# A change to a kernel

A Trainium2 kernel in raw Bass. Each change is traced through the code before it is run; then its result is given, and at the end why.

## The inputs

From the reference program:

~~~python
kernel_name = 'mk_adaln_d1_jaxref_r8_c516b9'
~~~

The reference program's inputs, by name, type and shape:

~~~text
L0_attn_x: float32 [2, 512, 256]
L0_attn_in_proj_w: float32 [1288, 256]
L0_attn_conv_w: float32 [768, 1, 4]
L0_attn_conv_b: float32 [768]
L0_attn_A_log: float32 [8]
L0_attn_D: float32 [8]
L0_attn_dt_bias: float32 [8]
L0_attn_norm_w: float32 [512]
L0_attn_out_proj_w: float32 [256, 512]
L0_ffn_Wg: float32 [256, 8]
L0_ffn_W1: float32 [8, 256, 352]
L0_ffn_W3: float32 [8, 256, 352]
L0_ffn_W2: float32 [8, 352, 256]
L0_ffn_sw1: float32 [256, 352]
L0_ffn_sw3: float32 [256, 352]
L0_ffn_sw2: float32 [352, 256]
L0_c: float32 [2, 256]
L0_wmod: float32 [256, 1536]
~~~

## The kernel

This version passes the check below. Parts that the changes do not touch are left out, as marked.

~~~python
from contextlib import ExitStack
import concourse.bass as bass
from concourse import mybir
P = 128
D = 256
KD = D // P
NB = 2
L = 512
NT = NB * L // P
TB = L // P
DI = 512
MD = DI // P
NH = 8
HD = DI // NH
NS = 128
Q = 64
NQ = P // Q
TAPS = 4
MC = MD + 2
DPROJ = 2 * DI + 2 * NS + NH
NE = 8
EB = 4
CAP = NB * L // NE
HID = 352
JH = 3
HJ = [0, P, HID - P]
DUP = HJ[1] + P - HJ[2]
EPS = 1e-5
C_CW = 0
C_CB = C_CW + MC * TAPS
C_NW = C_CB + MC
C_D = C_NW + MD
C_AL = C_D + MD
C_DB = C_AL + NH
C_C = C_DB + NH
C_WG = C_C + KD * NB
NPACK = C_WG + KD * NE
SA, CA, GA, SB, CB, GB = range(6)
def build(nc, x, in_w, out_w, pack, wmod, w1, w3, w2, sw1, sw3, sw2, out):
    f32, f32r, bf16, i32 = mybir.dt.float32, mybir.dt.float32r, mybir.dt.bfloat16, mybir.dt.int32
    ALU, ACT, AX = mybir.AluOpType, mybir.ActivationFunctionType, mybir.AxisListType
    mod_rows = nc.dram_tensor("mod_rows", (NB, 4, D), f32, kind="Internal").ap()
    xd = nc.dram_tensor("xd", (NE * CAP + NB * L, D), f32, kind="Internal").ap()
    oe = nc.dram_tensor("oe", (NE * CAP, D), f32, kind="Internal").ap()
    with ExitStack() as ctx:
        def sb(name, shape, dt=f32):
            return ctx.enter_context(nc.sbuf_tensor(name, shape, dt))
        def sem(name):
            return ctx.enter_context(nc.semaphore(name))
        ident = sb("ident", [P, P])
# ... lines 51 to 69 left out
        ew1 = sb("ew1", [P, EB, KD, HID])
        ew3 = sb("ew3", [P, EB, KD, HID])
        ew2 = sb("ew2", [P, EB, JH, D])
# ... lines 73 to 91 left out
        NDT = NT * NH
# ... lines 93 to 120 left out
        flat = sb("flat", [P, NT])
        dlt = sb("dlt", [P, NT])
        dest = sb("dest", [P, NT], i32)
        src = sb("src", [P, NT], i32)
        ex = sb("ex", [P, NT, NE])
        es = sb("es", [P, NT])
        gate = sb("gate", [P, NT])
        sg = acc
        shact = wm_flat.rearrange("p (j n) -> p j n", j=JH)
        eact = sb("eact", [P, 2, JH, P])
        xg = zs[:, 0:2, :].rearrange("p m (e d) -> p (m e) d", d=D)
        oes = zs[:, 2:4, :].rearrange("p m (e d) -> p (m e) d", d=D)
        gath = xcT[:, 0:2, :].rearrange("p m (t d) -> p (m t) d", d=D)
        res = xcT[:, 2:4, :].rearrange("p m (t d) -> p (m t) d", d=D)
        with ExitStack() as mixer:
            def sb_mixer(name, shape):
                return mixer.enter_context(nc.sbuf_tensor(name, shape, f32))
            win = sb_mixer("win", [P, KD, DPROJ])
            wo = sb_mixer("wo", [P, MD, D])
# ... lines 140 to 153 left out
            gside, gtest = (m[0:NB, :, :, :].rearrange("b r m n -> b (r m n)")
                            .rearrange("b (u s d) -> b u s d", u=2, s=2) for m in (yg, sq))
        w1h, w1r = sb("w1h", [P, 2, KD, HID], f32r), sb("w1r", [P, 2, KD, HID], f32r)
        w3h, w3r = sb("w3h", [P, 2, KD, HID], f32r), sb("w3r", [P, 2, KD, HID], f32r)
        w2h, w2r = sb("w2h", [P, 2, JH, D], f32r), sb("w2r", [P, 2, JH, D], f32r)
        xdh, xdr = sb("xdh", [P, 2, KD, P], f32r), sb("xdr", [P, 2, KD, P], f32r)
        acth, actr = sb("acth", [P, 2, JH, P], f32r), sb("actr", [P, 2, JH, P], f32r)
        bank = [ctx.enter_context(nc.psum_tensor(f"bank{i}", [P, 512], f32))[:, :] for i in range(8)]
        SEG, ST, X, BG, YD, YOFF, YT, MISC = range(8)
        proj_bank = [2, 3, 4, 5]
        mc_ps = bank[6][:, 0:2 * NB * KD]
        dt_ps = bank[7][:, 0:NDT]
        out_ps = bank[MISC][:, 0:D]
        small_ps = bank[YT][:, 0:(2 + NQ) * TB * NH]
        ssq_ps = bank[MISC][:, 352:352 + NT]
        lg_ps = bank[BG][:, 4 * P - NT * NE:4 * P]
        pos_ps = bank[YD][:, 0:NT * NE]
        b_ps = bank[BG][:, 0:P]
        g_ps = bank[BG][:, P:P + Q]
        h2T_ps = bank[BG][:, P + Q:P + Q + D]
        up_bank = [(0, 1), (5, 6)]
        down_bank = [3, 4]
        xdT_bank = [X, MISC]
        sd_bank = [0, 1, 5, 6]
        s_pack, s_x = sem("pack_in"), [sem(f"x{t}_in") for t in range(NT)]
        s_wma, s_wmb = sem("wmod_a_in"), sem("wmod_b_in")
        s_winx, s_winz = sem("winx_in"), sem("winz_in")
        s_wo, s_shw, s_sh2 = sem("wo_in"), sem("shared_up_in"), sem("shared_down_in")
        s_ew = [sem(f"expert{e}_in") for e in range(NE)]
        s_rowout, s_rowin = sem("mod_rows_out"), sem("mod_rows_in")
        s_zeroed, s_scat, s_xg = sem("xd_zeroed"), sem("scattered"), [sem(f"slots{q}_in") for q in range(NE // 2)]
        s_oeout, s_gath, s_out = sem("expert_out"), [sem(f"gathered{t}") for t in range(NT)], sem("stored")
        s_pc, s_const = sem("pool_chain"), sem("constants")
        s_mrow, s_rstd, s_expa, s_en = sem("mod_rows_sb"), sem("rstd"), sem("exp_a"), sem("exp_neg")
        s_al, s_xdd, s_sdec, s_yg = sem("a_masked"), sem("x_decayed"), sem("state_decayed"), sem("y_gated")
        s_rr, s_rstd2, s_shg, s_pad = sem("rrms"), sem("rstd2"), sem("shared_gated"), sem("w2_pads")
        s_sc, s_hT, s_tap, s_xc, s_zs = sem("silu_c"), sem("hT"), sem("first_tap"), sem("conv_silu"), sem("z_silu")
        s_mraw, s_dec, s_l, s_btok = sem("mod_rows_raw"), sem("decays"), sem("decay_matrix"), sem("b_tokens")
        s_sq, s_h2T = sem("y_squared"), sem("h2T")
        s_sg, s_ex = sem("up_silu"), sem("gate_exp")
        s_xdh, s_wh, s_ah = sem("slots_high"), sem("up_weights_high"), sem("act_high")
        s_xdr, s_wr, s_w2, s_ar = sem("slots_rest"), sem("up_weights_rest"), sem("down_weights_split"), sem("act_rest")
        s_vc = sem("vector_chain")
        s_ve, s_xn, s_mcol, s_conv = sem("variance"), sem("x_normed"), sem("mod_cols"), sem("conv_done")
        s_nabs, s_dt, s_wog = sem("neg_abs"), sem("time_steps"), sem("wo_gated")
        s_m, s_xdt, s_gm = sem("m_matrix"), sem("x_dt"), sem("g_masked")
        s_yoffe, s_y, s_st = sem("yoff_scaled"), sem("y_sum"), sem("states")
        s_sqs, s_cent = sem("squares_summed"), sem("x_centred")
        s_ydx, s_rv, s_x1, s_ve2, s_h2 = sem("y_plus_dx"), sem("mean_square"), sem("x1"), sem("variance2"), sem("h2_rows")
        s_sh, s_oh, s_dest, s_gate = sem("logits_shifted"), sem("one_hot"), sem("slots"), sem("gates")
        s_pre = sem("shared_added")
        s_act, s_oes, s_fin = sem("up_act"), sem("expert_rows"), sem("final_rows")
        p_mc, p_mt, p_hT, p_dt, p_proj = sem("p_mod_cols"), sem("p_mod_rows"), sem("p_hT"), sem("p_dt"), sem("p_proj")
        p_small, p_xtok, p_bg, p_seg = sem("p_small"), sem("p_x_tokens"), sem("p_b_g"), sem("p_seg")
        p_yd, p_yoff, p_st, p_yT, p_ssq, p_out = sem("p_y_diag"), sem("p_y_off"), sem("p_state"), sem("p_yT"), sem("p_sum_squares"), sem("p_out")
        p_h2T, p_lg, p_pos = sem("p_h2T"), sem("p_logits"), sem("p_positions")
        p_up, p_xdT, p_dn, p_sd = sem("p_up"), sem("p_slots_T"), sem("p_down"), sem("p_shared_down")
        block = ctx.enter_context(nc.Block())
        def tok(c):
            return slice(c * P, (c + 1) * P)
        def seq(b):
            return slice(b * L, (b + 1) * L)
        def decays_before(c, q):
            return NQ * c + q + 1 - (c // TB + 1)
        PROJ = [0, 1, MC, 2, 3, MC + 1, 4, 5, MC + 2, MC + 3]
        NPROJ = MC + MD
        def place(b, q):
            return b * NPROJ + PROJ.index(q)
        UPS = [("shared", b, j) for b in range(NB) for j in range(JH)] + [("expert", e, 0) for e in range(NE)]
        NSH = NB * JH
        @block.sync
        def _(sp):
# ... lines 226 to 245 left out
            sp.dma_start(shw2[:, 0:2, :], sw2[0:2 * P, :].rearrange("(j p) n -> p j n", p=P)).then_inc(s_sh2, 16)
            sp.dma_start(shw2[DUP:P, 2, :], sw2[2 * P:HID, :]).then_inc(s_sh2, 16)
            sp.wait_ge(s_const, 1)
            for e in range(NE):
                sp.dma_start(xd[e * CAP:(e + 1) * CAP, :], zero[:, :]).then_inc(s_zeroed, 16)
            sp.wait_ge(s_pad, 1)
            def load_expert(e):
                q = e % EB
                if e >= EB:
                    sp.wait_ge(s_wr, e - EB + 1)
                    sp.wait_ge(s_w2, e - EB + 1)
                sp.dma_start(ew1[:, q, :, :], w1[e].rearrange("(k p) n -> p k n", p=P)).then_inc(s_ew[e], 16)
                sp.dma_start(ew3[:, q, :, :], w3[e].rearrange("(k p) n -> p k n", p=P)).then_inc(s_ew[e], 16)
                sp.dma_start(ew2[:, q, 0:2, :], w2[e, 0:2 * P, :].rearrange("(j p) n -> p j n", p=P)).then_inc(s_ew[e], 16)
                sp.dma_start(ew2[DUP:P, q, 2, :], w2[e, 2 * P:HID, :]).then_inc(s_ew[e], 16)
            for e in range(EB):
                load_expert(e)
            sp.wait_ge(s_scat, 16 * NT)
# ... lines 264 to 277 left out
        def _(pool):
            chained = [0]
            def then_wait(ins):
                chained[0] += 1
                ins.then_inc(s_pc, 1)
                pool.wait_ge(s_pc, chained[0])
# ... lines 284 to 288 left out
            pool.memset(half[:, :, :], 1.0)
            then_wait(pool.memset(ident[:, :], 0.0))
            pool.affine_select(out=ident[:, :], in_=ident[:, :], compare_op=ALU.not_equal, fill=1.0,
                               base=0, pattern=[[-1, P]], channel_multiplier=1)
# ... lines 293 to 336 left out
            pool.memset(shw2[0:DUP, 2, :], 0.0)
            pool.memset(ew2[0:DUP, :, 2, :], 0.0).then_inc(s_pad, 1)
            def masked_a(c):
                if c >= 2:
                    pool.wait_ge(p_seg, c - 1)
                pool.tensor_tensor(al[:, c % 2, :, :], le[:, :].unsqueeze(1).to_broadcast([P, NH, Q]),
                                   a[:, c, :].unsqueeze(2).to_broadcast([P, NH, Q]), ALU.mult).then_inc(s_al, 1)
            def rest_decay(c):
                pool.wait_ge(s_xdt, c + 1)
                pool.wait_ge(s_dec, c // TB + 1)
                if c >= 2:
                    pool.wait_ge(p_st, NQ * (c - 1))
                pool.tensor_tensor(xdd[:, c % 2, :].rearrange("p (h d) -> p h d", h=NH),
                                   xdt[:, c % 2, :].rearrange("p (h d) -> p h d", h=NH),
                                   dec[:, c // TB, 1, c % TB, :].unsqueeze(2).to_broadcast([P, NH, HD]),
                                   ALU.mult).then_inc(s_xdd, 1)
            def decayed_state(c, q):
                if c % TB == 0 and q == 0:
                    return
                pool.wait_ge(s_st, NQ * c + q)
                before = st[:, c % 2, 0, :] if q else st[:, (c - 1) % 2, NQ - 1, :]
                pool.tensor_tensor(stdec[:, q, :].rearrange("p (h d) -> p h d", h=NH),
                                   before.rearrange("p (h d) -> p h d", h=NH),
                                   dec[:, c // TB, 2 + q, c % TB, :].unsqueeze(2).to_broadcast([P, NH, HD]),
                                   ALU.mult).then_inc(s_sdec, 1)
            def gated(c):
                pool.wait_ge(s_ydx, c + 1)
                pool.wait_ge(s_zs, MD * (c // TB + 1))
                if c >= 2:
                    pool.wait_ge(p_out, c - 1)
                pool.tensor_tensor(yg[:, c % 2, :, :], ydx[:, c % 2, :, :], zs[:, :, tok(c)], ALU.mult).then_inc(s_yg, 1)
# ... lines 368 to 370 left out
            def gated_shared_weights(b):
                pool.wait_ge(s_rowin, 16)
                pool.wait_ge(s_sh2, 32)
                pool.wait_ge(s_pad, 1)
                pool.tensor_tensor(shw2g[:, b, :, :], shw2[:, :, :],
                                   mrow[:, b, GB - GA, :].unsqueeze(1).to_broadcast([P, JH, D]),
                                   ALU.mult).then_inc(s_shg, 1)
            def rrms(c):
                pool.wait_ge(s_rv, c + 1)
                pool.tensor_tensor(rr[:, c:c + 1], rv[:, c:c + 1], neg_half[:, 0:1], ALU.pow).then_inc(s_rr, 1)
            def norm2(c):
                pool.wait_ge(s_ve2, c + 1)
                pool.tensor_tensor(rstd2[:, c:c + 1], ve2[:, c:c + 1], neg_half[:, 0:1], ALU.pow).then_inc(s_rstd2, 1)
            def scatter(b):
                pool.wait_ge(s_dest, b + 1)
                pool.wait_ge(s_zeroed, 16 * NE)
                for t in range(b * TB, (b + 1) * TB):
                    pool.indirect_dma_start(out=xd, out_offset=bass.IndirectOffsetOnAxis(ap=dest[:, t:t + 1], axis=0),
                                            in_=h2[:, t, :], in_offset=None).then_inc(s_scat, 16)
            rest_decay(0)
            rest_decay(1)
            for c in range(NT):
                decayed_state(c, 1)
                if c + 1 < NT:
                    if c == 0:
                        decayed_state(1, 0)
                        masked_a(2)
                    else:
                        if c + 2 < NT:
                            masked_a(c + 2)
# ... lines 401 to 406 left out
                if c >= 2:
                    norm2(c - 2)
                if 2 <= c < 2 + NB:
                    gated_shared_weights(c - 2)
            rrms(NT - 2)
            gated(NT - 1)
            norm2(NT - 2)
            rrms(NT - 1)
            norm2(NT - 1)
            def split_down_weights(e):
                pool.wait_ge(s_ew[e], 64)
                if e == 0:
                    pool.wait_ge(p_ssq, NT)
                if e >= 2:
                    pool.wait_ge(p_dn, e - 1)
                then_wait(pool.tensor_copy(w2h[:, e % 2, :, :], ew2[:, e % EB, :, :]))
                pool.tensor_tensor(w2r[:, e % 2, :, :], ew2[:, e % EB, :, :], w2h[:, e % 2, :, :],
                                   ALU.subtract).then_inc(s_w2, 1)
            def act_rest(e):
                pool.wait_ge(s_ah, e + 1)
                pool.tensor_tensor(actr[:, e % 2, :, :], eact[:, e % 2, :, :], acth[:, e % 2, :, :],
                                   ALU.subtract).then_inc(s_ar, 1)
            scatter(0)
            split_down_weights(0)
            split_down_weights(1)
            scatter(1)
            for e in range(NE):
                act_rest(e)
                if e + 2 < NE:
                    split_down_weights(e + 2)
            pool.wait_ge(s_oeout, 16 * NE)
            for t in range(NT):
                pool.indirect_dma_start(out=gath[:, t, :], out_offset=None, in_=oe,
                                        in_offset=bass.IndirectOffsetOnAxis(ap=src[:, t:t + 1], axis=0)).then_inc(s_gath[t], 16)
        @block.scalar
        def _(act):
            act.wait_ge(s_pack, 16)
            act.activation(sc[:, :], pk[:, C_C:C_C + KD * NB], ACT.Silu).then_inc(s_sc, 1)
            act.wait_ge(s_mcol, 1)
            def hT_out(b):
                for i in range(2):
                    act.wait_ge(p_hT, 2 * b + i + 1)
                    for k in range(KD):
                        act.activation(hT[:, k, (2 * b + i) * 2 * P:(2 * b + i + 1) * 2 * P],
                                       bank[i][:, k * 2 * P:(k + 1) * 2 * P], ACT.Identity,
                                       bias=mcol[:, (SA * NB + b) * KD + k:(SA * NB + b) * KD + k + 1],
                                       scale=mcol[:, (CA * NB + b) * KD + k:(CA * NB + b) * KD + k + 1]).then_inc(s_hT, 1)
            def first_tap(b, m):
                n, i = place(b, m), b * MC + m
                act.wait_ge(p_proj, n + 1)
                if i >= 3:
                    act.wait_ge(s_xc, i - 2)
                act.activation(acc[:, i % 3, :], bank[proj_bank[n % 4]], ACT.Identity,
                               bias=pk[:, C_CB + m:C_CB + m + 1],
                               scale=pk[:, C_CW + m * TAPS + TAPS - 1:C_CW + m * TAPS + TAPS]).then_inc(s_tap, 1)
            def conv_silu(i):
                b, m = divmod(i, MC)
                act.wait_ge(s_conv, i + 1)
                act.activation(xcT[:, m, seq(b)], acc[:, i % 3, :], ACT.Silu).then_inc(s_xc, 1)
            def z_silu(b, m):
                n = place(b, MC + m)
                act.wait_ge(p_proj, n + 1)
                act.activation(zs[:, m, seq(b)], bank[proj_bank[n % 4]], ACT.Silu).then_inc(s_zs, 1)
            hT_out(0)
            for b in range(NB):
                for q in PROJ:
# ... lines 473 to 483 left out
                    if i == 3:
                        act.wait_ge(p_mt, 1)
                        for k in range(2):
                            act.activation(mrow_sb[:, 2 * k:2 * k + 2, :].rearrange("b q d -> b (q d)"),
                                           bank[k][0:NB, :], ACT.Copy).then_inc(s_mraw, 1)
            conv_silu(NB * MC - 1)
            def decays(b):
                act.wait_ge(p_small, b + 1)
                act.activation(dec[:, b, :, :, :].rearrange("p q t h -> p (q t h)"), small_ps, ACT.Exp).then_inc(s_dec, 1)
            def decay_matrix(c):
                act.wait_ge(p_seg, c + 1)
                if c >= 2:
                    act.wait_ge(p_yd, c - 1)
                act.activation(lm[:, c % 2, :, :].rearrange("p h l -> p (h l)"),
                               bank[SEG], ACT.Exp).then_inc(s_l, 1)
            def b_tokens(c):
                act.wait_ge(p_bg, c + 1)
                if c >= 2:
                    act.wait_ge(p_st, NQ * (c - 1))
                act.activation(btok[:, c % 2, :], b_ps, ACT.Copy).then_inc(s_btok, 1)
            def heads_scaled(out, ps, scale):
                for h in range(NH):
                    cols = slice(h * HD, (h + 1) * HD)
                    ins = act.activation(out[:, cols], ps[:, cols], ACT.Copy, scale=scale[:, h:h + 1])
                return ins
            def y_off(c):
                act.wait_ge(p_yoff, c + 1)
                if c >= 1:
                    act.wait_ge(s_y, c)
                heads_scaled(yoff, bank[YOFF], dec[:, c // TB, 0, c % TB, :]).then_inc(s_yoffe, 1)
            def y_squared(c):
                act.wait_ge(s_yg, c + 1)
                if c >= 2:
                    act.wait_ge(s_sqs, c - 1)
                act.activation(sq[:, c % 2, :, :].rearrange("p m n -> p (m n)"),
                               yg[:, c % 2, :, :].rearrange("p m n -> p (m n)"), ACT.Square).then_inc(s_sq, 1)
            def h2T_out(t):
                act.wait_ge(p_h2T, t + 1)
                act.activation(h2T[:, :, tok(t)], h2T_ps.rearrange("p (k n) -> p k n", k=KD), ACT.Copy).then_inc(s_h2T, 1)
            def up_silu(u):
                kind, e, j = UPS[u]
                act.wait_ge(p_up, u + 1)
                if u >= 2:
                    act.wait_ge(s_act, u - 1)
                n = L if kind == "shared" else JH * P
                act.activation(sg[:, u % 2, 0:n], bank[up_bank[u % 2][0]][:, 0:n], ACT.Silu).then_inc(s_sg, 1)
            def up_weights_high(e):
                act.wait_ge(s_ew[e], 64)
                if e == 0:
                    act.wait_ge(p_ssq, NT)
                if e >= 2:
                    act.wait_ge(p_up, NSH + e - 1)
                for high, w in ((w1h, ew1), (w3h, ew3)):
                    ins = act.activation(high[:, e % 2, :, :].rearrange("p k n -> p (k n)"),
                                         w[:, e % EB, :, :].rearrange("p k n -> p (k n)"), ACT.Copy)
                ins.then_inc(s_wh, 1)
            def slots_high(e):
                act.wait_ge(p_xdT, e + 1)
                if e >= 2:
                    act.wait_ge(p_up, NSH + e - 1)
                act.activation(xdh[:, e % 2, :, :].rearrange("p k n -> p (k n)"),
                               bank[xdT_bank[e % 2]][:, 0:KD * P], ACT.Copy).then_inc(s_xdh, 1)
            def act_high(e):
                act.wait_ge(s_act, NSH + e + 1)
                if e >= 2:
                    act.wait_ge(p_dn, e - 1)
                act.activation(acth[:, e % 2, :, :].rearrange("p j n -> p (j n)"),
                               eact[:, e % 2, :, :].rearrange("p j n -> p (j n)"), ACT.Copy).then_inc(s_ah, 1)
            decays(0)
            b_tokens(0)
            decay_matrix(0)
            for c in range(NT):
                if c + 1 == TB:
                    decays(1)
                if c + 1 < NT:
                    b_tokens(c + 1)
                    decay_matrix(c + 1)
# ... lines 561 to 566 left out
            up_silu(0)
            h2T_out(NT - 3)
            h2T_out(NT - 2)
            up_silu(1)
            h2T_out(NT - 1)
            for u in range(2, NSH):
                up_silu(u)
                if u < 4:
                    up_weights_high(u - 2)
            slots_high(0)
            for e in range(NE):
                if e + 1 < NE:
                    slots_high(e + 1)
                up_silu(NSH + e)
                if e + 2 < NE:
                    up_weights_high(e + 2)
                act_high(e)
            act.wait_ge(s_sh, NB)
            act.activation(ex[:, :, :].rearrange("p t e -> p (t e)"), sh[:, :, :].rearrange("p t e -> p (t e)"),
                           ACT.Exp).then_inc(s_ex, 1)
        @block.vector
        def _(dve):
            vec = nc.vector
            chained = [0]
            def then_wait(ins):
                chained[0] += 1
                ins.then_inc(s_vc, 1)
                dve.wait_ge(s_vc, chained[0])
            def norm1(b):
# ... lines 596 to 601 left out
                then_wait(ins)
                bt = slice(b * TB, (b + 1) * TB)
                vec.tensor_scalar(ve[:, bt], mv[:, bt, 1], EPS, None, ALU.add).then_inc(s_ve, 1)
                dve.wait_ge(s_rstd, b + 1)
                for t in range(b * TB, (b + 1) * TB):
                    vec.tensor_scalar(xn[:, t, :], xs[:, t, :], mv[:, t, 0:1], rstd[:, t:t + 1],
                                      ALU.subtract, ALU.mult).then_inc(s_xn, 1)
            def conv(b, m):
                n, i = place(b, m), b * MC + m
                dve.wait_ge(s_tap, i + 1)
                ps = bank[proj_bank[n % 4]]
                for s in range(1, TAPS):
                    w = C_CW + m * TAPS + TAPS - 1 - s
                    ins = vec.scalar_tensor_tensor(acc[:, i % 3, s:L], ps[:, 0:L - s], pk[:, w:w + 1],
                                                   acc[:, i % 3, s:L], ALU.mult, ALU.add)
                    if s < TAPS - 1:
# ... lines 618 to 654 left out
            def gated_out_weights(b):
                dve.wait_ge(s_rowin, 16)
                dve.wait_ge(s_wo, 16)
                for m in range(MD):
                    vec.scalar_tensor_tensor(wog[:, b, m, :], wo[:, m, :], pk[:, C_NW + m:C_NW + m + 1],
                                             mrow[:, b, 0, :], ALU.mult, ALU.mult).then_inc(s_wog, 1)
            def x_dt(c):
                dve.wait_ge(p_xtok, c + 1)
                if c >= 2:
                    dve.wait_ge(p_yd, c - 1)
                    dve.wait_ge(s_xdd, c - 1)
                vec.tensor_tensor(xdt[:, c % 2, :].rearrange("p (h d) -> p h d", h=NH),
                                  bank[X].rearrange("p (h d) -> p h d", h=NH),
                                  dt[:, c, :].unsqueeze(2).to_broadcast([P, NH, HD]), ALU.mult).then_inc(s_xdt, 1)
            def g_masked(c):
                dve.wait_ge(s_btok, c + 1)
                vec.tensor_tensor(gm[:, c % 2, :], g_ps, le[:, :], ALU.mult).then_inc(s_gm, 1)
            def m_matrix(c):
                dve.wait_ge(s_l, c + 1)
                dve.wait_ge(s_gm, c + 1)
                vec.tensor_tensor(lm[:, c % 2, :, :], lm[:, c % 2, :, :],
                                  gm[:, c % 2, :].unsqueeze(1).to_broadcast([P, NH, Q]), ALU.mult).then_inc(s_m, 1)
            def y_sum(c):
                dve.wait_ge(s_yoffe, c + 1)
                dve.wait_ge(p_yd, c + 1)
                if c >= 2:
                    dve.wait_ge(p_yT, c - 1)
                vec.tensor_tensor(y[:, c % 2, :], yoff, bank[YD], ALU.add).then_inc(s_y, 1)
            def state(c, q):
# ... lines 684 to 690 left out
                vec.tensor_tensor(st[:, c % 2, q, :], stdec[:, q, :], bank[ST], ALU.add).then_inc(s_st, 1)
            def y_plus_dx(c):
                dve.wait_ge(p_yT, c + 1)
                if c >= 2:
                    dve.wait_ge(s_yg, c - 1)
                for m in range(MD):
                    ins = vec.scalar_tensor_tensor(ydx[:, c % 2, m, :], xcT[:, m, tok(c)], pk[:, C_D + m:C_D + m + 1],
                                                   bank[YT][:, m * P:(m + 1) * P], ALU.mult, ALU.add)
                ins.then_inc(s_ydx, 1)
            def squares_summed(t):
                dve.wait_ge(s_sq, t + 1)
                if t >= 2:
                    dve.wait_ge(p_ssq, t - 1)
                vec.tensor_reduce(sqs[:, t % 2, :], sq[:, t % 2, :, :].rearrange("p m n -> p n m"),
                                  AX.X, ALU.add).then_inc(s_sqs, 1)
            def mean_square(t):
                dve.wait_ge(p_ssq, t + 1)
                vec.tensor_scalar(rv[:, t:t + 1], ssq_ps[:, t:t + 1], 1.0 / DI, EPS, ALU.mult, ALU.add).then_inc(s_rv, 1)
            def x1_stats(t):
                dve.wait_ge(s_rr, t + 1)
                vec.scalar_tensor_tensor(xs[:, t, :], out_ps, rr[:, t:t + 1], xs[:, t, :],
                                         ALU.mult, ALU.add).then_inc(s_x1, 1)
                dve.wait_ge(s_x1, t + 1)
                then_wait(vec.bn_stats(stats2[:, :], xs[:, t, :]))
                then_wait(vec.bn_aggr(mv2[:, t, :], stats2[:, :]))
                vec.tensor_scalar(ve2[:, t:t + 1], mv2[:, t, 1:2], EPS, None, ALU.add).then_inc(s_ve2, 1)
                vec.scalar_tensor_tensor(cent[:, :], xs[:, t, :], mv2[:, t, 0:1], mrow[:, t // TB, CB - GA, :],
                                         ALU.subtract, ALU.mult).then_inc(s_cent, 1)
            def h2_rows(t):
                dve.wait_ge(s_cent, t + 1)
                dve.wait_ge(s_rstd2, t + 1)
                vec.scalar_tensor_tensor(h2[:, t, :], cent[:, :], rstd2[:, t:t + 1], mrow[:, t // TB, SB - GA, :],
                                         ALU.mult, ALU.add).then_inc(s_h2, 1)
            def route(b):
                ts, n = slice(b * TB, (b + 1) * TB), [P, TB, NE]
                lg = lg_ps.rearrange("p (t e) -> p t e", e=NE)[:, ts, :]
                dve.wait_ge(p_lg, (b + 1) * TB)
                if b == 0:
                    dve.wait_ge(s_h2T, TB + 1)
                then_wait(vec.tensor_reduce(mx[:, ts], lg, AX.X, ALU.max))
                ins = vec.tensor_tensor(sh[:, ts, :], lg, mx[:, ts].unsqueeze(2).to_broadcast(n), ALU.subtract)
                ins.then_inc(s_sh, 1)
                dve.wait_ge(s_sh, b + 1)
                then_wait(vec.scalar_tensor_tensor(cand[:, ts, :], sh[:, ts, :], 0.0, rank[:, :, :], ALU.is_ge, ALU.mult))
                then_wait(vec.tensor_reduce(best[:, ts], cand[:, ts, :], AX.X, ALU.max))
                then_wait(vec.tensor_tensor(oh[:, ts, :], cand[:, ts, :], best[:, ts].unsqueeze(2).to_broadcast(n), ALU.is_equal))
                for t in range(b * TB, (b + 1) * TB):
                    if t == 0:
                        ins = vec.memset(pre[:, 0, :], 0.0)
                    else:
                        ins = vec.tensor_tensor(pre[:, t, :], pre[:, t - 1, :], oh[:, t - 1, :], ALU.add)
                    if t % TB < TB - 1:
                        then_wait(ins)
                ins.then_inc(s_oh, 1)
                then_wait(vec.tensor_tensor(offs[:, ts, :], oh[:, ts, :], slot0[:, :, :], ALU.mult))
                then_wait(vec.tensor_reduce(off[:, ts], offs[:, ts, :], AX.X, ALU.add))
            def slots(b):
                ts = slice(b * TB, (b + 1) * TB)
                dve.wait_ge(p_pos, b + 1)
                then_wait(vec.tensor_tensor(cnts[:, ts, :], pos_ps.rearrange("p (t e) -> p t e", e=NE)[:, ts, :],
                                            oh[:, ts, :], ALU.mult))
                then_wait(vec.tensor_reduce(cnt[:, ts], cnts[:, ts, :], AX.X, ALU.add))
                vec.tensor_scalar(keep[:, ts], cnt[:, ts], float(CAP), None, ALU.is_le)
                then_wait(vec.tensor_tensor(flat[:, ts], cnt[:, ts], off[:, ts], ALU.add))
                then_wait(vec.tensor_tensor(dlt[:, ts], flat[:, ts], spill[:, ts], ALU.subtract))
                then_wait(vec.tensor_tensor(dlt[:, ts], dlt[:, ts], keep[:, ts], ALU.mult))
                vec.tensor_tensor(src[:, ts], flat[:, ts], keep[:, ts], ALU.mult)
                vec.tensor_tensor(dest[:, ts], dlt[:, ts], spill[:, ts], ALU.add).then_inc(s_dest, 1)
            dve.wait_ge(s_const, 1)
            x_dt(0)
# ... lines 761 to 764 left out
            for c in range(NT):
# ... lines 766 to 772 left out
                if c >= 2:
                    squares_summed(c - 2)
                if c >= 1:
                    y_plus_dx(c - 1)
                if c >= 2:
                    mean_square(c - 2)
                    x1_stats(c - 2)
                if c + 1 < NT:
                    state(c + 1, 0)
                if c >= 2:
                    h2_rows(c - 2)
                y_sum(c)
            def up_act(u):
                kind, e, j = UPS[u]
                dve.wait_ge(s_sg, u + 1)
                g, w = bank[up_bank[u % 2][1]], sg[:, u % 2, :]
                if kind == "shared":
                    vec.tensor_tensor(shact[:, j, seq(e)], w, g, ALU.mult).then_inc(s_act, 1)
                else:
                    if e >= 2:
                        dve.wait_ge(s_ar, e - 1)
                    vec.tensor_tensor(eact[:, e % 2, :, :].rearrange("p j n -> p (j n)"), w[:, 0:JH * P],
                                      g[:, 0:JH * P], ALU.mult).then_inc(s_act, 1)
            squares_summed(NT - 2)
            y_plus_dx(NT - 1)
            mean_square(NT - 2)
            route(0)
            x1_stats(NT - 2)
            squares_summed(NT - 1)
            h2_rows(NT - 2)
            up_act(0)
            mean_square(NT - 1)
            x1_stats(NT - 1)
            h2_rows(NT - 1)
            slots(0)
            up_act(1)
            route(1)
            slots(1)
            def up_weights_rest(e):
                dve.wait_ge(s_wh, e + 1)
                for rest, high, w in ((w1r, w1h, ew1), (w3r, w3h, ew3)):
                    ins = vec.tensor_tensor(rest[:, e % 2, :, :], w[:, e % EB, :, :], high[:, e % 2, :, :], ALU.subtract)
                ins.then_inc(s_wr, 1)
            def slots_rest(e):
                dve.wait_ge(s_xdh, e + 1)
                vec.tensor_tensor(xdr[:, e % 2, :, :].rearrange("p k n -> p (k n)"), bank[xdT_bank[e % 2]][:, 0:KD * P],
                                  xdh[:, e % 2, :, :].rearrange("p k n -> p (k n)"), ALU.subtract).then_inc(s_xdr, 1)
            def expert_rows(e):
                dve.wait_ge(p_dn, e + 1)
                vec.tensor_copy(oes[:, e, :], bank[down_bank[e % 2]][:, 0:D]).then_inc(s_oes, 1)
            for u in range(2, NSH):
                up_act(u)
                if u < 4:
                    up_weights_rest(u - 2)
            slots_rest(0)
            for e in range(NE):
                if e + 1 < NE:
                    slots_rest(e + 1)
                up_act(NSH + e)
                if e + 2 < NE:
                    up_weights_rest(e + 2)
                if e >= 2:
                    expert_rows(e - 2)
            expert_rows(NE - 2)
            expert_rows(NE - 1)
            def shared_added(t):
                dve.wait_ge(p_sd, t + 1)
                vec.tensor_tensor(res[:, t, :], xs[:, t, :], bank[sd_bank[t % 4]][:, 0:D], ALU.add).then_inc(s_pre, 1)
            for t in range(2):
                shared_added(t)
            dve.wait_ge(s_ex, 1)
            then_wait(vec.tensor_reduce(es[:, :], ex[:, :, :], AX.X, ALU.add))
# ... lines 845 to 856 left out
        def _(pe):
            mm = pe.matmul
            pe.wait_ge(s_sc, 1)
            def transposed_x(b):
                for i in range(TB):
# ... lines 862 to 864 left out
                    for k in range(KD):
                        at = (k * 2 + i % 2) * P
                        ins = pe.transpose(bank[i // 2][:, at:at + P], xn[:, b * TB + i, k * P:(k + 1) * P], ident[:, :])
                    if i % 2:
                        ins.then_inc(p_hT, 1)
            def wait_read(n):
                b, i = divmod(n, NPROJ)
                if PROJ[i] < MC:
                    pe.wait_ge(s_conv, b * MC + PROJ[i] + 1)
                else:
                    pe.wait_ge(s_zs, b * MD + PROJ[i] - MC + 1)
            def project(b, q):
                n = place(b, q)
                col = DI + q * P if q < MC else (q - MC) * P
                if n >= 4:
                    wait_read(n - 4)
                for k in range(KD):
                    ins = mm(bank[proj_bank[n % 4]], win[:, k, col:col + P], hT[:, k, seq(b)],
                             start=(k == 0), stop=(k == KD - 1))
                ins.then_inc(p_proj, 1)
# ... lines 885 to 951 left out
            def state_sum(c, q):
                pe.wait_ge(s_btok, c + 1)
                pe.wait_ge(s_xdd, c + 1)
                if c >= 1 or q:
                    pe.wait_ge(s_st, NQ * c + q)
                rows = slice(q * Q, (q + 1) * Q)
                mm(bank[ST], btok[rows, c % 2, :], xdd[rows, c % 2, :], start=True, stop=True).then_inc(p_st, 1)
            def off_diagonal(c):
                if c == 0:
# ... lines 961 to 998 left out
            def sum_squares(c):
                pe.wait_ge(s_sqs, c + 1)
                if c >= 1:
                    pe.wait_ge(s_x1, c)
                mm(ssq_ps[:, c:c + 1], sqs[:, c % 2, :], ones[:, 0:1], start=True, stop=True).then_inc(p_ssq, 1)
            def h2_transposed(t):
                pe.wait_ge(s_h2, t + 1)
# ... lines 1006 to 1010 left out
                for k in range(KD):
                    ins = pe.transpose(h2T_ps[:, k * P:(k + 1) * P], h2[:, t, k * P:(k + 1) * P], ident[:, :])
                ins.then_inc(p_h2T, 1)
            def logits(t):
                pe.wait_ge(s_h2T, t + 1)
                pe.wait_ge(s_gm, min(t + 6, NT))
                if t >= TB:
                    pe.wait_ge(s_sh, 1)
                for k in range(KD):
                    ins = mm(lg_ps[:, t * NE:(t + 1) * NE], h2T[:, k, tok(t)], pk[:, C_WG + k * NE:C_WG + (k + 1) * NE],
                             start=(k == 0), stop=(k == KD - 1))
                ins.then_inc(p_lg, 1)
            def positions(b):
                pe.wait_ge(s_oh, b + 1)
                pe.wait_ge(s_y, NT)
                if b == 1:
                    pe.wait_ge(s_dest, 1)
                n = TB * NE
                ps = pos_ps[:, b * n:(b + 1) * n]
                ts = slice(b * TB, (b + 1) * TB)
                mm(ps, le_b[:, :], oh[:, ts, :].rearrange("p t e -> p (t e)"), start=True, stop=False)
                mm(ps, ones_b[:, :], pre[:, ts, :].rearrange("p t e -> p (t e)"), start=False, stop=True).then_inc(p_pos, 1)
            def up_shared(u, q):
                _, b, j = UPS[u]
                if q == 0:
# ... lines 1036 to 1042 left out
                    if u >= 2:
                        pe.wait_ge(s_act, u - 1)
                    pe.wait_ge(s_h2T, TB * (b + 1))
                w = (shw1, shw3)[q]
                for k in range(KD):
                    ins = mm(bank[up_bank[u % 2][q]], w[:, k, HJ[j]:HJ[j] + P], h2T[:, k, seq(b)],
                             start=(k == 0), stop=(k == KD - 1))
                if q:
                    ins.then_inc(p_up, 1)
            def slots_transposed(e):
                pe.wait_ge(s_xg[e // 2], 16)
                if e == 1:
                    pe.wait_ge(s_dest, NB)
                if e >= 2:
                    pe.wait_ge(s_xdr, e - 1)
                for k in range(KD):
                    ins = pe.transpose(bank[xdT_bank[e % 2]][:, k * P:(k + 1) * P],
                                       xg[:, e, k * P:(k + 1) * P], ident[:, :])
                ins.then_inc(p_xdT, 1)
            def up_expert(e):
                u, r = NSH + e, e % 2
                pe.wait_ge(s_wr, e + 1)
                pe.wait_ge(s_xdr, e + 1)
                pe.wait_ge(s_act, u - 1)
                for q, (high, rest) in enumerate(((w1h, w1r), (w3h, w3r))):
                    for j in range(JH):
                        ps = bank[up_bank[u % 2][q]][:, j * P:(j + 1) * P]
                        for k in range(KD):
                            cols = slice(HJ[j], HJ[j] + P)
                            mm(ps, high[:, r, k, cols], xdh[:, r, k, :], start=(k == 0), stop=False)
                            mm(ps, high[:, r, k, cols], xdr[:, r, k, :], start=False, stop=False)
                            ins = mm(ps, rest[:, r, k, cols], xdh[:, r, k, :], start=False, stop=(k == KD - 1))
                ins.then_inc(p_up, 1)
            def down_expert(e):
                r = e % 2
                pe.wait_ge(s_ar, e + 1)
                pe.wait_ge(s_w2, e + 1)
                if e >= 2:
                    pe.wait_ge(s_oes, e - 1)
                ps = bank[down_bank[e % 2]][:, 0:D]
                for j in range(JH):
                    mm(ps, acth[:, r, j, :], w2h[:, r, j, :], start=(j == 0), stop=False)
                    mm(ps, acth[:, r, j, :], w2r[:, r, j, :], start=False, stop=False)
                    ins = mm(ps, actr[:, r, j, :], w2h[:, r, j, :], start=False, stop=(j == JH - 1))
                ins.then_inc(p_dn, 1)
            def down_shared(t):
                pe.wait_ge(s_shg, NB)
                pe.wait_ge(s_act, len(UPS))
                if t >= 4:
                    pe.wait_ge(s_pre, t - 3)
                for j in range(JH):
                    ins = mm(bank[sd_bank[t % 4]][:, 0:D], shact[:, j, tok(t)], shw2g[:, t // TB, j, :],
                             start=(j == 0), stop=(j == JH - 1))
                ins.then_inc(p_sd, 1)
            small(0)
# ... lines 1098 to 1140 left out
            up_shared(3, 1)
            for u in range(4, NSH):
                for q in range(2):
                    up_shared(u, q)
            slots_transposed(0)
            for e in range(NE):
                if e + 1 < NE:
                    slots_transposed(e + 1)
                up_expert(e)
                if e >= 2:
                    down_expert(e - 2)
            down_expert(NE - 2)
            down_expert(NE - 1)
            for t in range(NT):
                down_shared(t)
def kernel(L0_attn_x, L0_attn_in_proj_w, L0_attn_conv_w, L0_attn_conv_b, L0_attn_A_log, L0_attn_D,
           L0_attn_dt_bias, L0_attn_norm_w, L0_attn_out_proj_w, L0_ffn_Wg, L0_ffn_W1, L0_ffn_W3,
           L0_ffn_W2, L0_ffn_sw1, L0_ffn_sw3, L0_ffn_sw2, L0_c, L0_wmod):
    import numpy as np
    import concourse.bacc as bacc
    from concourse.bass_utils import run_bass_kernel_spmd
    def blocks(m):
        m = np.asarray(m)
        m = m.reshape(-1, P, int(np.prod(m.shape[1:])) if m.ndim > 1 else 1)
        return m.transpose(1, 0, 2).reshape(P, -1)
    pack = np.concatenate([
# ... lines 1167 to 1170 left out
    ins = {
        "x": L0_attn_x, "in_w": np.asarray(L0_attn_in_proj_w).T, "out_w": np.asarray(L0_attn_out_proj_w).T,
        "pack": pack, "wmod": L0_wmod, "w1": L0_ffn_W1, "w3": L0_ffn_W3, "w2": L0_ffn_W2,
        "sw1": L0_ffn_sw1, "sw3": L0_ffn_sw3, "sw2": L0_ffn_sw2,
    }
    nc = bacc.Bacc("TRN2", target_bir_lowering=False, num_devices=1)
    arrays, aps = {}, {}
    for name, value in ins.items():
        value = np.ascontiguousarray(value)
        arrays[f"in_{name}"] = value
        aps[name] = nc.dram_tensor(f"in_{name}", value.shape, mybir.dt.from_np(value.dtype), kind="ExternalInput").ap()
    aps["out"] = nc.dram_tensor("out_x", (NB, L, D), mybir.dt.float32, kind="ExternalOutput").ap()
# ... lines 1183 to 1185 left out
~~~

## The check

Each version is built for the chip and then run in the instruction-level simulator with its race detector on. The run must end, and the outputs must be finite and agree with the reference within bounds. A version can fail by a data race, a semaphore race, a deadlock, NaN or inf, wrong values, a read of memory that it has not written, or a refusal by the build. The simulator fills memory that was never written with NaN and refuses most reads of bytes that still belong to an earlier tile. The race detector takes semaphore waits and drains, with what follows from them, as order. Queue order serves between TensorE's matmuls and transposes, except in the row-tile case below; on another engine it does not order a compute instruction's write after an earlier compute instruction's read, whatever the distance. It also counts as data races, when nothing orders them, two engines on one PSUM bank and 32-partition quadrant, reads included; two matmuls from different row tiles of one tiling mode into one bank and quadrant; and two Pool instructions in which different Q7 cores both read or both write the same 16 partitions, the cores being counted from each operand's start partition. A wait on an engine's compute instruction covers its earlier compute instructions. Most reads of SBUF or PSUM bytes last written under another tensor's name are refused, padding included.

## Change 1, to the kernel above

~~~diff
--- before.py
+++ after.py
@@ -127,7 +127,7 @@
         gate = sb("gate", [P, NT])
         sg = acc
         shact = wm_flat.rearrange("p (j n) -> p j n", j=JH)
-        eact = sb("eact", [P, 2, JH, P])
+        eact = sb("eact", [P, 2, HID])
         xg = zs[:, 0:2, :].rearrange("p m (e d) -> p (m e) d", d=D)
         oes = zs[:, 2:4, :].rearrange("p m (e d) -> p (m e) d", d=D)
         gath = xcT[:, 0:2, :].rearrange("p m (t d) -> p (m t) d", d=D)
@@ -173,7 +173,8 @@
         h2T_ps = bank[BG][:, P + Q:P + Q + D]
         up_bank = [(0, 1), (5, 6)]
         down_bank = [3, 4]
-        xdT_bank = [X, MISC]
+        xdT_ps = bank[MISC][:, 0:KD * P]
+        actT_ps = bank[X][:, 0:JH * P]
         sd_bank = [0, 1, 5, 6]
         s_pack, s_x = sem("pack_in"), [sem(f"x{t}_in") for t in range(NT)]
         s_wma, s_wmb = sem("wmod_a_in"), sem("wmod_b_in")
@@ -192,6 +193,7 @@
         s_sq, s_h2T = sem("y_squared"), sem("h2T")
         s_sg, s_ex = sem("up_silu"), sem("gate_exp")
         s_xdh, s_wh, s_ah = sem("slots_high"), sem("up_weights_high"), sem("act_high")
+        s_w2h = sem("down_weights_high")
         s_xdr, s_wr, s_w2, s_ar = sem("slots_rest"), sem("up_weights_rest"), sem("down_weights_split"), sem("act_rest")
         s_vc = sem("vector_chain")
         s_ve, s_xn, s_mcol, s_conv = sem("variance"), sem("x_normed"), sem("mod_cols"), sem("conv_done")
@@ -207,6 +209,7 @@
         p_small, p_xtok, p_bg, p_seg = sem("p_small"), sem("p_x_tokens"), sem("p_b_g"), sem("p_seg")
         p_yd, p_yoff, p_st, p_yT, p_ssq, p_out = sem("p_y_diag"), sem("p_y_off"), sem("p_state"), sem("p_yT"), sem("p_sum_squares"), sem("p_out")
         p_h2T, p_lg, p_pos = sem("p_h2T"), sem("p_logits"), sem("p_positions")
+        p_actT = sem("p_act_T")
         p_up, p_xdT, p_dn, p_sd = sem("p_up"), sem("p_slots_T"), sem("p_down"), sem("p_shared_down")
         block = ctx.enter_context(nc.Block())
         def tok(c):
@@ -413,27 +416,16 @@
             norm2(NT - 2)
             rrms(NT - 1)
             norm2(NT - 1)
-            def split_down_weights(e):
-                pool.wait_ge(s_ew[e], 64)
-                if e == 0:
-                    pool.wait_ge(p_ssq, NT)
-                if e >= 2:
-                    pool.wait_ge(p_dn, e - 1)
-                then_wait(pool.tensor_copy(w2h[:, e % 2, :, :], ew2[:, e % EB, :, :]))
+            def down_weights_rest(e):
+                pool.wait_ge(s_w2h, e + 1)
                 pool.tensor_tensor(w2r[:, e % 2, :, :], ew2[:, e % EB, :, :], w2h[:, e % 2, :, :],
                                    ALU.subtract).then_inc(s_w2, 1)
-            def act_rest(e):
-                pool.wait_ge(s_ah, e + 1)
-                pool.tensor_tensor(actr[:, e % 2, :, :], eact[:, e % 2, :, :], acth[:, e % 2, :, :],
-                                   ALU.subtract).then_inc(s_ar, 1)
             scatter(0)
-            split_down_weights(0)
-            split_down_weights(1)
+            down_weights_rest(0)
+            down_weights_rest(1)
             scatter(1)
-            for e in range(NE):
-                act_rest(e)
-                if e + 2 < NE:
-                    split_down_weights(e + 2)
+            for e in range(2, NE):
+                down_weights_rest(e)
             pool.wait_ge(s_oeout, 16 * NE)
             for t in range(NT):
                 pool.indirect_dma_start(out=gath[:, t, :], out_offset=None, in_=oe,
@@ -525,7 +517,7 @@
                 act.wait_ge(p_up, u + 1)
                 if u >= 2:
                     act.wait_ge(s_act, u - 1)
-                n = L if kind == "shared" else JH * P
+                n = L if kind == "shared" else HID
                 act.activation(sg[:, u % 2, 0:n], bank[up_bank[u % 2][0]][:, 0:n], ACT.Silu).then_inc(s_sg, 1)
             def up_weights_high(e):
                 act.wait_ge(s_ew[e], 64)
@@ -534,21 +526,24 @@
                 if e >= 2:
                     act.wait_ge(p_up, NSH + e - 1)
                 for high, w in ((w1h, ew1), (w3h, ew3)):
-                    ins = act.activation(high[:, e % 2, :, :].rearrange("p k n -> p (k n)"),
-                                         w[:, e % EB, :, :].rearrange("p k n -> p (k n)"), ACT.Copy)
-                ins.then_inc(s_wh, 1)
+                    act.activation(high[:, e % 2, :, :].rearrange("p k n -> p (k n)"),
+                                   w[:, e % EB, :, :].rearrange("p k n -> p (k n)"), ACT.Copy).then_inc(s_wh, 1)
+            def down_weights_high(e):
+                act.wait_ge(s_pad, 1)
+                if e >= 2:
+                    act.wait_ge(p_dn, e - 1)
+                act.activation(w2h[:, e % 2, :, :].rearrange("p j n -> p (j n)"),
+                               ew2[:, e % EB, :, :].rearrange("p j n -> p (j n)"), ACT.Copy).then_inc(s_w2h, 1)
             def slots_high(e):
                 act.wait_ge(p_xdT, e + 1)
                 if e >= 2:
                     act.wait_ge(p_up, NSH + e - 1)
-                act.activation(xdh[:, e % 2, :, :].rearrange("p k n -> p (k n)"),
-                               bank[xdT_bank[e % 2]][:, 0:KD * P], ACT.Copy).then_inc(s_xdh, 1)
+                act.activation(xdh[:, e % 2, :, :].rearrange("p k n -> p (k n)"), xdT_ps, ACT.Copy).then_inc(s_xdh, 1)
             def act_high(e):
-                act.wait_ge(s_act, NSH + e + 1)
+                act.wait_ge(p_actT, e + 1)
                 if e >= 2:
                     act.wait_ge(p_dn, e - 1)
-                act.activation(acth[:, e % 2, :, :].rearrange("p j n -> p (j n)"),
-                               eact[:, e % 2, :, :].rearrange("p j n -> p (j n)"), ACT.Copy).then_inc(s_ah, 1)
+                act.activation(acth[:, e % 2, :, :].rearrange("p j n -> p (j n)"), actT_ps, ACT.Copy).then_inc(s_ah, 1)
             decays(0)
             b_tokens(0)
             decay_matrix(0)
@@ -573,14 +568,19 @@
                 up_silu(u)
                 if u < 4:
                     up_weights_high(u - 2)
+                    down_weights_high(u - 2)
             slots_high(0)
             for e in range(NE):
                 if e + 1 < NE:
                     slots_high(e + 1)
                 up_silu(NSH + e)
+                if e >= 1:
+                    act_high(e - 1)
                 if e + 2 < NE:
                     up_weights_high(e + 2)
-                act_high(e)
+                if e >= 2:
+                    down_weights_high(e)
+            act_high(NE - 1)
             act.wait_ge(s_sh, NB)
             act.activation(ex[:, :, :].rearrange("p t e -> p (t e)"), sh[:, :, :].rearrange("p t e -> p (t e)"),
                            ACT.Exp).then_inc(s_ex, 1)
@@ -790,33 +790,21 @@
                     vec.tensor_tensor(shact[:, j, seq(e)], w, g, ALU.mult).then_inc(s_act, 1)
                 else:
                     if e >= 2:
-                        dve.wait_ge(s_ar, e - 1)
-                    vec.tensor_tensor(eact[:, e % 2, :, :].rearrange("p j n -> p (j n)"), w[:, 0:JH * P],
-                                      g[:, 0:JH * P], ALU.mult).then_inc(s_act, 1)
-            squares_summed(NT - 2)
-            y_plus_dx(NT - 1)
-            mean_square(NT - 2)
-            route(0)
-            x1_stats(NT - 2)
-            squares_summed(NT - 1)
-            h2_rows(NT - 2)
-            up_act(0)
-            mean_square(NT - 1)
-            x1_stats(NT - 1)
-            h2_rows(NT - 1)
-            slots(0)
-            up_act(1)
-            route(1)
-            slots(1)
+                        dve.wait_ge(p_actT, e - 1)
+                    vec.tensor_tensor(eact[:, e % 2, :], w[:, 0:HID], g[:, 0:HID], ALU.mult).then_inc(s_act, 1)
             def up_weights_rest(e):
-                dve.wait_ge(s_wh, e + 1)
-                for rest, high, w in ((w1r, w1h, ew1), (w3r, w3h, ew3)):
+                for i, (rest, high, w) in enumerate(((w1r, w1h, ew1), (w3r, w3h, ew3))):
+                    dve.wait_ge(s_wh, 2 * e + i + 1)
                     ins = vec.tensor_tensor(rest[:, e % 2, :, :], w[:, e % EB, :, :], high[:, e % 2, :, :], ALU.subtract)
                 ins.then_inc(s_wr, 1)
             def slots_rest(e):
                 dve.wait_ge(s_xdh, e + 1)
-                vec.tensor_tensor(xdr[:, e % 2, :, :].rearrange("p k n -> p (k n)"), bank[xdT_bank[e % 2]][:, 0:KD * P],
+                vec.tensor_tensor(xdr[:, e % 2, :, :].rearrange("p k n -> p (k n)"), xdT_ps,
                                   xdh[:, e % 2, :, :].rearrange("p k n -> p (k n)"), ALU.subtract).then_inc(s_xdr, 1)
+            def act_rest(e):
+                dve.wait_ge(s_ah, e + 1)
+                vec.tensor_tensor(actr[:, e % 2, :, :].rearrange("p j n -> p (j n)"), actT_ps,
+                                  acth[:, e % 2, :, :].rearrange("p j n -> p (j n)"), ALU.subtract).then_inc(s_ar, 1)
             def expert_rows(e):
                 dve.wait_ge(p_dn, e + 1)
                 vec.tensor_copy(oes[:, e, :], bank[down_bank[e % 2]][:, 0:D]).then_inc(s_oes, 1)
@@ -829,10 +817,13 @@
                 if e + 1 < NE:
                     slots_rest(e + 1)
                 up_act(NSH + e)
+                if e >= 1:
+                    act_rest(e - 1)
+                if e >= 2:
+                    expert_rows(e - 2)
                 if e + 2 < NE:
                     up_weights_rest(e + 2)
-                if e >= 2:
-                    expert_rows(e - 2)
+            act_rest(NE - 1)
             expert_rows(NE - 2)
             expert_rows(NE - 1)
             def shared_added(t):
@@ -1051,13 +1042,10 @@
                     ins.then_inc(p_up, 1)
             def slots_transposed(e):
                 pe.wait_ge(s_xg[e // 2], 16)
-                if e == 1:
-                    pe.wait_ge(s_dest, NB)
-                if e >= 2:
-                    pe.wait_ge(s_xdr, e - 1)
+                if e >= 1:
+                    pe.wait_ge(s_xdr, e)
                 for k in range(KD):
-                    ins = pe.transpose(bank[xdT_bank[e % 2]][:, k * P:(k + 1) * P],
-                                       xg[:, e, k * P:(k + 1) * P], ident[:, :])
+                    ins = pe.transpose(xdT_ps[:, k * P:(k + 1) * P], xg[:, e, k * P:(k + 1) * P], ident[:, :])
                 ins.then_inc(p_xdT, 1)
             def up_expert(e):
                 u, r = NSH + e, e % 2
@@ -1065,14 +1053,19 @@
                 pe.wait_ge(s_xdr, e + 1)
                 pe.wait_ge(s_act, u - 1)
                 for q, (high, rest) in enumerate(((w1h, w1r), (w3h, w3r))):
-                    for j in range(JH):
-                        ps = bank[up_bank[u % 2][q]][:, j * P:(j + 1) * P]
-                        for k in range(KD):
-                            cols = slice(HJ[j], HJ[j] + P)
-                            mm(ps, high[:, r, k, cols], xdh[:, r, k, :], start=(k == 0), stop=False)
-                            mm(ps, high[:, r, k, cols], xdr[:, r, k, :], start=False, stop=False)
-                            ins = mm(ps, rest[:, r, k, cols], xdh[:, r, k, :], start=False, stop=(k == KD - 1))
+                    ps = bank[up_bank[u % 2][q]][:, 0:HID]
+                    for k in range(KD):
+                        mm(ps, xdh[:, r, k, :], high[:, r, k, :], start=(k == 0), stop=False)
+                        mm(ps, xdh[:, r, k, :], rest[:, r, k, :], start=False, stop=False)
+                        ins = mm(ps, xdr[:, r, k, :], high[:, r, k, :], start=False, stop=(k == KD - 1))
                 ins.then_inc(p_up, 1)
+            def act_transposed(e):
+                pe.wait_ge(s_act, NSH + e + 1)
+                if e >= 1:
+                    pe.wait_ge(s_ar, e)
+                for j in range(JH):
+                    ins = pe.transpose(actT_ps[:, j * P:(j + 1) * P], eact[:, e % 2, HJ[j]:HJ[j] + P], ident[:, :])
+                ins.then_inc(p_actT, 1)
             def down_expert(e):
                 r = e % 2
                 pe.wait_ge(s_ar, e + 1)
@@ -1147,8 +1140,11 @@
                 if e + 1 < NE:
                     slots_transposed(e + 1)
                 up_expert(e)
+                if e >= 1:
+                    act_transposed(e - 1)
                 if e >= 2:
                     down_expert(e - 2)
+            act_transposed(NE - 1)
             down_expert(NE - 2)
             down_expert(NE - 1)
             for t in range(NT):
~~~

### Trace

1. The diff, in order.
- `eact` goes from `[P, 2, JH, P]` to `[P, 2, HID]`.
- `xdT_bank` (X, MISC) becomes `xdT_ps` in MISC and `actT_ps` in X. Semaphores `s_w2h` and `p_actT` are added.
- Pool: `split_down_weights` and `act_rest` go, and `down_weights_rest` (w2r, `s_w2h`, `s_w2`) comes.
- Scalar: `up_silu` width HID; `s_wh` counts twice per expert; new `down_weights_high`; `slots_high` reads `xdT_ps`; `act_high` reads `actT_ps`; the calls move in the expert loop.
- Vector: `up_act` waits on `p_actT` and writes the new `eact`. Fifteen calls from `squares_summed(NT - 2)` to `slots(1)` are deleted. `up_weights_rest` and `slots_rest` change, `act_rest` is new, and the expert loop is reordered.
- TensorE: `slots_transposed` uses one bank; `up_expert` swaps operands; `act_transposed` is new with its calls.

2. Shapes and banks. `eact` shrinks from 768 to 704 fp32 per partition, so no space sum is needed. `HJ = [0, 128, 224]`, so the last slice of `eact[:, e % 2, HJ[j]:HJ[j] + P]` ends at 352 = HID, inside the tensor. `xdT_ps` takes 1024 bytes of bank 7, `actT_ps` 1536 bytes of bank 2 and the up product 1408 bytes of its bank; each fits the 2 KiB bank. The chunk j = 2 repeats DUP = 32 hidden columns, and their weight rows are zeroed by `pool.memset(ew2[0:DUP, :, 2, :], 0.0)`, so the layout of the new down product agrees. Closed.

3. Operands. In `up_expert` the stationary operand is `xdh[:, r, k, :]`, 128 columns, and the moving one `high[:, r, k, :]`, 352 columns; the Trainium skill's page on TensorE allows a moving operand of 128×512. The output is tokens on partitions by HID, which matches `eact`. All of these tiles were f32r already. `act_transposed` is an fp32 transpose through `ident`, as for the slots. No Pool operand is in PSUM: the subtraction that now reads `actT_ps` has moved to the Vector engine. No build refusal follows from the printed lines.

4. Counts of `s_wh`. Each `up_weights_high(e)` adds two, so for e = 0 the waits are 1 and 2, for e = 4 they are 9 and 10, and for e = 7 they are 15 and 16. `dve.wait_ge(s_wh, 2 * e + i + 1)` meets them exactly. All increments come from one engine. Closed.

5. `s_w2h` and the ew2 read. Does `down_weights_high` read `ew2` before its load, since it has no wait for `s_ew[e]` of its own? It is issued after `up_weights_high(e)` on the same engine, which has `act.wait_ge(s_ew[e], 64)`; for e = 2, `up_weights_high(2)` is issued in trip 0 and `down_weights_high(2)` in trip 2. Closed by that wait. Reload of the slot waits for `s_w2`, which follows `s_w2h`.

6. The activation transposes. Trip 0 of TensorE does `up_expert(0)`; trip 1 `up_expert(1)` and `act_transposed(0)`, which waits for `s_act` 7; trip 2 `act_transposed(1)`, which waits for `s_ar` 1, then `down_expert(0)`. ACT does `act_high(0)` in trip 1 after `up_silu(7)`, and Vector `act_rest(0)` after `up_act(7)`. The expert part has no evident cycle of its own, provided that `s_act` counts as it used to.

7. Does `s_act` still count so? The diff deletes `up_act(0)` and `up_act(1)` along with the rest of that block. The printed Vector program then has only `for u in range(2, NSH): up_act(u)` and the expert ones. No added line calls indices 0 or 1. So the count is two short: NSH + NE = 14 was the full figure, and 12 remain.

8. What else was in the deleted block? `y_plus_dx(NT - 1)`, `squares_summed`, `mean_square` and `x1_stats` for the last two tiles, the last two `h2_rows`, `route(0)`, `slots(0)`, `route(1)` and `slots(1)`. Are they called elsewhere? The loop over c runs 0 to 7 with `y_plus_dx(c - 1)`, reaching index 6, and `squares_summed(c - 2)`, `x1_stats(c - 2)` and `h2_rows(c - 2)`, reaching index 5. No printed line replaces the tail; the added lines after `up_act` go straight to `def up_weights_rest(e)`.

9. The waits on those increments. `y_plus_dx` adds one `s_ydx` per call, so 7 is its end value. Pool's `gated(NT - 1)` has `pool.wait_ge(s_ydx, c + 1)`, that is 8, and stops there. It stands before `scatter(0)`, so neither scatter nor any `down_weights_rest` is issued. Further on, `pool.wait_ge(s_dest, b + 1)` would stop it too, because `slots` has no caller.

10. Could the Vector engine supply the count later? After `y_sum(7)` it goes to `up_act(2)`, which waits for `s_sg` 3. That needs `up_silu(2)` on ACT, which has `act.wait_ge(s_act, u - 1)`, here 1. `s_act` is still 0, since its first increment would come from `up_act(2)` itself. This is a closed cycle: ACT for Vector, Vector for ACT. Even if the lines left out at 561 to 566 let ACT through to there, the cycle holds; the lines 845 to 856 stand after the stuck instruction and cannot help.

11. Sync. `sp.wait_ge(s_scat, 16 * NT)` needs the scatters of Pool, so it stops as well. TensorE's `h2_transposed(6)` waits for `s_h2` 7 where only 6 come, if its printed wait is reached.

12. Could a race appear before the hang? The altered expert instructions come after the stuck points: on Vector after `up_act(2)`, on Pool after `gated(7)`, on ACT after `up_silu(2)` and on TensorE after the shared ups, which need `s_h2T` through `TB * (b + 1)`. The dropped `s_dest` wait in `slots_transposed(1)`, which had guarded MISC, is also beyond them. The prefix that does run is that of the passing kernel with work removed only from the Vector tail, so no new pair of accesses arises there. The out-of-line helpers (partly left out: conv, diagonal, h2_transposed, kernel, norm1, off_diagonal, out_project, prep, small, state, transposed_x, up_shared, y_transposed) are not touched by the diff.

13. Weighing. The expert rewrite is consistent in shapes and counts, but the deleted calls take away increments that remain awaited, on every schedule: `s_ydx` stays at 7 for a wait of 8, and `up_silu(2)` and `up_act(2)` wait for each other. The forecast is a hang, met before any of the new expert instructions runs.

Verdict before the run: it deadlocks (chance of passing: 2 in 100).

### Result

The version deadlocked.

~~~text
DeadlockException: Deadlock detected!
simulate(): machine quiescent with 18 timeline(s) still parked — deadlock:
  core 0 I-101: parked on SemWait { wait: SyncWait { sync_type: semaphore, id: 127, ant_name: Some("scattered"), wait_mode: sem_ge_imm, wait_value: Some(128), wait_reg: None }, receive_overhead_ns: 0 }
  core 0 I-1287: parked on SemWait { wait: SyncWait { sync_type: semaphore, id: 167, ant_name: Some("up_silu"), wait_mode: sem_ge_imm, wait_value: Some(3), wait_reg: None }, receive_overhead_ns: 7 }
  core 0 I-2097: parked on SemWait { wait: SyncWait { sync_type: semaphore, id: 191, ant_name: Some("squares_summed"), wait_mode: sem_ge_imm, wait_value: Some(7), wait_reg: None }, receive_overhead_ns: 12 }
[cut]
~~~

## Trying a fix

Steps 7 and 8 found the deleted calls. The "squares_summed" wait for 7 is `sum_squares(6)` lacking `squares_summed(NT - 2)`; "up_silu" 3 is Vector's `up_act(2)`, "scattered" 128 is Sync. The repair must restore all fifteen calls, in order, after `up_act` is defined.

~~~diff
--- before.py
+++ after.py
@@ -793,4 +793,19 @@
                         dve.wait_ge(p_actT, e - 1)
                     vec.tensor_tensor(eact[:, e % 2, :], w[:, 0:HID], g[:, 0:HID], ALU.mult).then_inc(s_act, 1)
+            squares_summed(NT - 2)
+            y_plus_dx(NT - 1)
+            mean_square(NT - 2)
+            route(0)
+            x1_stats(NT - 2)
+            squares_summed(NT - 1)
+            h2_rows(NT - 2)
+            up_act(0)
+            mean_square(NT - 1)
+            x1_stats(NT - 1)
+            h2_rows(NT - 1)
+            slots(0)
+            up_act(1)
+            route(1)
+            slots(1)
             def up_weights_rest(e):
                 for i, (rest, high, w) in enumerate(((w1r, w1h, ew1), (w3r, w3h, ew3))):
~~~

The calls bring `s_sqs`, `s_ydx` and `s_h2` to 8, `s_dest` to 2 and `s_act` to 14, so Pool can scatter and the shared ups start. The expert rewrite now runs for the first time. Its waits close by count, and the dropped `s_dest` wait is covered through `s_scat` and `s_xg`. Left-out Sync lines and mixer space reused by `w2h` remain the risk; a pass is likely. Chance of passing: 88 in 100.

The patched version passed the check.

The pass confirms that the missing calls were the fault, and that the expert rewrite holds in the simulator; the patched version was not run on a chip. The patch cures the fault: it restores the tail's work and its increments, adds no order beyond that of the passing kernel and gives up no part of the rewrite. The forecast's cover through `s_xg` rests on the left-out Sync lines.

## Why change 1 failed

The code gives the rule: an awaited count can be reached only if calls that supply its increments remain. Before the change the tail, run after the loop over c, completed these counts, and its arithmetic is needed as well. A chip would hang as well (not run): the waits are part of the program, and the Trainium skill's page on debugging hangs lists unsatisfiable semaphore waits as a cause.

The trace in hindsight. The forecast of a hang was right. Steps 7 and 8 decided it: the deleted calls have no other caller.

Step 9 is false in "that is 8, and stops there". By the printed order Pool meets `rrms(NT - 2)` first, which waits for `s_rv` 7 where only 6 come; step 12's "on Pool after `gated(7)`" repeats the slip. Step 12 is also false in placing TensorE's stop at "the shared ups, which need `s_h2T`": TensorE is parked in `sum_squares(6)`, a wait that the trace does not name.

Step 12 places ACT's stop at `up_silu(2)`, which is false by the printed order. `h2T_out(NT - 2)` comes before that call and waits for `p_h2T` 7, which `h2_transposed(6)` cannot give, since it waits for `s_h2` 7 where only 6 come. ACT stops there at the latest. The cycle that steps 10 and 13 name is in the code, since the wait of `up_silu(2)` for `s_act` 1 could not be met either, but ACT does not reach it; step 10 left open whether it would.

The Vector stop of step 10 and the Sync stop of step 11 are confirmed. The pass of the patched version bears out steps 2 to 6 on the expert rewrite, for the simulator only.

To carry over. When a rewrite removes a block of calls beside the functions it edits, list each semaphore those calls increment and compare the count left with every remaining wait, engine by engine in issue order.
